# A change to a kernel

A Trainium2 kernel in raw Bass. Each change is traced through the code before it is run; then its result is given, and at the end why.

## The inputs

The reference program's inputs, by name, type and shape:

~~~text
x: float32 [4, 256, 256]
ctx_768: float32 [4, 4096, 192]
mask_BxS2_bf1: bool [4, 4096]
mask_BxS_bf1: bool [4, 256]
L0_xattn_Wq: float32 [256, 256]
L0_xattn_Wk: float32 [192, 256]
L0_xattn_Wv: float32 [192, 256]
L0_xattn_Wo: float32 [256, 256]
L0_attn_Wq: float32 [256, 512]
L0_attn_Wk: float32 [256, 512]
L0_attn_Wv: float32 [256, 512]
L0_attn_Wo: float32 [512, 256]
L0_ffn_gate_W: float32 [8, 256]
L0_ffn_gate_b: float32 [8]
L0_ffn_wi_W: float32 [1024, 256]
L0_ffn_wi_b: float32 [1024]
L0_ffn_wo_W: float32 [256, 1024]
L0_ffn_wo_b: float32 [256]
L0_ffn_lora_A: float32 [8, 4, 256]
L0_ffn_lora_B: float32 [8, 1024, 4]
L1_xattn_Wq: float32 [256, 128]
L1_xattn_Wk: float32 [192, 128]
L1_xattn_Wv: float32 [192, 256]
L1_xattn_W_film_in: float32 [256, 512]
L1_xattn_b_film_in: float32 [512]
L1_xattn_W_film_out: float32 [256, 512]
L1_xattn_b_film_out: float32 [512]
L1_xattn_g_norm_in: float32 [256]
L1_xattn_b_norm_in: float32 [256]
L1_xattn_g_norm_out: float32 [256]
L1_xattn_b_norm_out: float32 [256]
L1_xattn_g_ffn: float32 [256]
L1_xattn_b_ffn: float32 [256]
L1_xattn_W1: float32 [256, 1024]
L1_xattn_b1: float32 [1024]
L1_xattn_W2: float32 [1024, 256]
L1_xattn_b2: float32 [256]
L1_xattn_log_dt: float32 [256]
L1_xattn_A_re: float32 [256, 64]
L1_xattn_A_im: float32 [256, 64]
L1_xattn_C_re: float32 [256, 64]
L1_xattn_C_im: float32 [256, 64]
L1_xattn_D_skip: float32 [256]
L1_xattn_mod_gate: float32 []
L1_attn_Wq: float32 [256, 256]
L1_attn_bq: float32 [256]
L1_attn_Wk: float32 [256, 256]
L1_attn_bk: float32 [256]
L1_attn_Wv: float32 [256, 256]
L1_attn_bv: float32 [256]
L1_attn_Wp: float32 [256, 256]
L1_attn_bp: float32 [256]
L1_ffn_weight: float32 [256, 256]
L1_ffn_bias: float32 [256]
L1_ffn_delta_w: float32 [256, 8]
L1_ffn_delta_act: float32 [1]
~~~

## The kernel

This version passes the check below. Parts that the changes do not touch are left out, as marked.

~~~python
from contextlib import ExitStack, nullcontext
import numpy as np
import concourse.bass as bass
from concourse import mybir
F32 = mybir.dt.float32
BF16 = mybir.dt.bfloat16
I32 = mybir.dt.int32
U8 = mybir.dt.uint8
ALU = mybir.AluOpType
ACT = mybir.ActivationFunctionType
AX = mybir.AxisListType
NB, T, D, NK, CD = 4, 256, 256, 4096, 192
# ... lines 13 to 26 left out
    def up(self, key=None):
        self.n += self.step
        if key is not None:
            assert not self.counted or self.values[key] == self.n, key
            self.values[key] = self.n
        return self.sem, self.step
    def at(self, key):
        return self.sem, self.values[key] if self.counted else 1
    def now(self):
        return self.sem, self.n
# ... lines 37 to 55 left out
    def at(self, key):
        return self.aps[self.where[key]]
# ... lines 58 to 68 left out
    at = [0] * n
# ... lines 70 to 85 left out
def build(nc, dr, spec, out):
    ctx = ExitStack()
    with ctx:
        sigs = []
        held = {}
        def sig(name, step=1):
            s = Sig(ctx.enter_context(nc.semaphore(name)), step)
            sigs.append(s)
            return s
        def dsig(name):
            return sig("d_" + name, 16)
        names = [0]
        def sbt(c, name, shape, dt=F32):
            names[0] += 1
            return c.enter_context(nc.sbuf_tensor(f"{name}_{names[0]}", shape, dt))
        def pack(c, name, tile=None):
            n, items = spec[name]
            t = sbt(c, "pk_" + name, [128, n]) if tile is None else tile[:, 0:n]
            views = {}
            for k, (off, shape) in items.items():
                m = int(np.prod(shape))
                v = t[:, off:off + m]
                if len(shape) == 2:
                    v = v.rearrange("p (a b) -> p a b", a=shape[0])
                elif len(shape) == 3:
                    v = v.rearrange("p (a b c) -> p a b c", a=shape[0], b=shape[1])
                views[k] = v
            return t, views
        X = sbt(ctx, "X", [128, 2 * NB, 256])
# ... lines 115 to 120 left out
        t_const, cst = pack(ctx, "const")
# ... lines 122 to 146 left out
            return e.tensor_tensor(LNrs[:, i, :], LNve[:, i, :], cst["nhalf"], ALU.pow)
# ... lines 148 to 157 left out
        def two(ap, a=2):
            return ap.rearrange("p (a t) -> p a t", a=a)
        def row2(v, n=256):
            return v.rearrange("p (o n) -> p o n", o=1).broadcast_to([128, 2, n])
        def load(e, name, t, S):
            e.dma_start(t[:, :], dr["pk_" + name]).then_inc(*S.up(name))
        def stage_x0(c):
# ... lines 165 to 173 left out
            QS = [sbt(c, f"QS{i}", [100, 16, 256], BF16) for i in range(2)]
# ... lines 175 to 203 left out
            KG, NP, GI = sig("x0_key_low"), sig("x0_root"), sig("x0_pool_set")
# ... lines 205 to 269 left out
            def tensor(e):
# ... lines 271 to 424 left out
                def weighted(p, kt):
# ... lines 426 to 431 left out
                    acc = side.at(("acc", p))
# ... lines 433 to 493 left out
            def vector(e):
                def job(kind, b, *at):
# ... lines 496 to 577 left out
                    elif kind == "max":
                        g = at[0]
                        base = 33 * (4 * b + g)
                        rs = [ring.at(("max", b, g, j)) for j in range(2)]
                        if b + g > 0:
                            e.wait_ge(*max_rows(*divmod(4 * b + g - 1, 4)))
# ... lines 584 to 590 left out
                        with e.If_ne(reg["dve"], 1):
                            for u in range(32):
                                e.wait_ge(s_gp, base + u + 1)
                                e.tensor_reduce(MX[:, u // 4, u % 4:u % 4 + 1], rs[u % 2][:, :], AX.X, ALU.max).then_inc(s_gd, 1)
                            e.drain()
                            e.tensor_reduce(M8[:, :], MX[:, :, :], AX.X, ALU.max).then_inc(s_gd, 1)
                            e.wait_ge(s_gp, base + 33)
                            e.tensor_copy(MRW[:, :], rs[0][0:4, 0:256]).then_inc(s_gd, 1)
# ... lines 599 to 610 left out
                    elif kind == "tail":
                        g = at[0]
                        e.wait_ge(*TP.at((b, g)))
                        e.reciprocal(RC[:, :], side.at(("tail", b, g))[:, 0:256]).then_inc(*TC.up(("rc", b, g)))
# ... lines 615 to 618 left out
                    elif kind == "out":
                        xb = xrows(b)
                        e.wait_ge(*OP.at(b))
                        e.tensor_tensor(xb, two(side.at(("out", b))[:, :]), xb, ALU.add).then_inc(*XU.up(b))
# ... lines 623 to 631 left out
            def gpsimd(e):
                def job(kind, b, *at):
# ... lines 634 to 649 left out
                    elif kind == "q" and at[0] == 0:
                        if b == 0:
                            e.wait_ge(*LC.at("const"))
                        e.wait_ge(*QC.at(("ve", b)))
                        norm_root(e, 0).then_inc(*NP.up(b))
# ... lines 655 to 677 left out
                e.memset(VP[:, :, 0:272].rearrange("p k (h d) -> p k h d", d=17)[:, :, :, 16], 1.0).then_inc(*GI.up("ones"))
# ... lines 679 to 700 left out
            def sync(e):
# ... lines 702 to 738 left out
                e.dma_start(X[:, 0:2, :], xr[:, 0:2, :]).then_inc(*LX0.up("x0"))
# ... lines 740 to 752 left out
                e.dma_start(X[:, 2:8, :], xr[:, 2:8, :]).then_inc(*LX.up("x"))
# ... lines 754 to 760 left out
        def stage_hla(c):
# ... lines 762 to 770 left out
            M, V, S, NP = sig("hla_product"), sig("hla_masked"), sig("hla_copy"), sig("hla_root")
            order = woven([29] * NB, lag=2)
            def place(s):
                if s < 6:
                    return ("norm", "xt", "q", "k", "kn", "vn")[s], None
                if s < 26:
                    return "abcde"[(s - 6) % 5], (s - 6) // 5
                return ("f", "out", "add")[s - 26], 3
# ... lines 779 to 883 left out
            def scalar(e):
                for b, s in order:
# ... lines 886 to 891 left out
                    if step == "xt":
# ... lines 893 to 895 left out
                        acopy(e, XT[:, :, :], two(bank.at(("xt", b))[:, :])).then_inc(*S.up(("xt", b)))
                    elif step == "q":
                        e.wait_ge(*M.at(("q", b)))
                        acopy(e, QT[:, :, :], two(ring.at(("q", b))[:, :], 4)).then_inc(*S.up(("qt", b)))
                    elif step in ("kn", "vn"):
                        e.wait_ge(*M.at((step, b)))
                        acopy(e, (KN if step == "kn" else VN)[:, :, :], two(ring.at((step, b))[:, :])).then_inc(*S.up((step, b)))
# ... lines 903 to 908 left out
                    elif step == "e":
                        e.wait_ge(*M.at(("ut", b, i)))
                        acopy(e, UN[:, :, :], two(bank.at(("ut", b, i))[:, 0:256])).then_inc(*S.up(("un", b, i)))
            def vector(e):
                def causal(nm, b, i, mask, dst):
                    for g in range(2):
                        src = two(ring.at((nm, b, i, g))[:, :])[:, :, 0:384]
                        e.wait_ge(*M.at((nm, b, i, g)))
                        e.tensor_tensor(dst[:, 2 * g:2 * g + 2, :], src, row2(mask, 384), ALU.mult).then_inc(*V.up((nm, b, i, g)))
                e.wait_ge(*LH.at("hla"))
                for b, s in order:
                    XN, KT, A, Mq, Bm = (nb[nm, b % 2] for nm in ("XN", "KT", "A", "Mq", "Bm"))
                    step, i = place(s)
                    if step == "norm":
                        norm_stats(e, b % 2, xrows(b), V, ("ve", b))
                        e.wait_ge(*NP.at(b))
                        norm_apply(e, b % 2, xrows(b), XN, V, ("xn", b))
                    elif step == "k":
                        e.wait_ge(*M.at(("k", b)))
                        e.tensor_copy(KT[:, :, :], two(ring.at(("k", b))[:, :], 4)).then_inc(*V.up(("kt", b)))
# ... lines 929 to 936 left out
                    elif step == "add":
                        e.wait_ge(*M.at(("out", b)))
                        e.tensor_tensor(xrows(b), two(bank.at(("out", b))[:, :]), xrows(b), ALU.add).then_inc(*V.up(("x", b)))
            def gpsimd(e):
                for b, s in order:
                    if s == 0:
                        e.wait_ge(*V.at(("ve", b)))
                        norm_root(e, b % 2).then_inc(*NP.up(b))
# ... lines 945 to 970 left out
        def stage_moe(c, x1a):
# ... lines 972 to 989 left out
            M, V, S, NP, GZ, LW = sig("moe_product"), sig("moe_vector"), sig("moe_inter"), sig("moe_root"), sig("moe_zero"), dsig("w_moe")
# ... lines 991 to 1014 left out
            def tensor(e):
                for kind, *at in plan:
                    if kind == "keys":
                        if at[1] == 0:
                            e.wait_ge(*LA.at("x1a"))
# ... lines 1020 to 1081 left out
            def scalar(e):
                for kind, *at in plan:
# ... lines 1084 to 1099 left out
                    elif kind == "moe":
                        b, s = at
                        i = b % 2
                        if s == 1:
# ... lines 1104 to 1106 left out
                            acopy(e, XT[i][:, :, :], two(bank.at(("xt", b))[:, :])).then_inc(*S.up(("xt", b)))
# ... lines 1108 to 1116 left out
            def vector(e):
# ... lines 1118 to 1131 left out
                def table(nm, fh, part):
# ... lines 1133 to 1135 left out
                    if part == 0:
                        e.wait_ge(*V4.now())
                        e.tensor_copy(B[:, :, 0], z["b0"][:, fs] if nm == "u" else ws["vb"].broadcast_to([128, 128])).then_inc(*V4.up())
                        if nm == "v":
                            e.tensor_copy(A[:, fs, 0], ws["va"].broadcast_to([128, 128])).then_inc(*V4.up())
# ... lines 1141 to 1155 left out
                for kind, *at in plan:
                    if kind == "s4d" and at[0] == "setup":
# ... lines 1158 to 1165 left out
                        e.reciprocal(z["den"], z["den"]).then_inc(*V4.up())
# ... lines 1167 to 1181 left out
                    elif kind == "s4d" and at[0] == "table":
                        nm, fh, part = at[1:]
# ... lines 1184 to 1193 left out
                    elif kind == "moe":
# ... lines 1195 to 1197 left out
                        if s == 0:
                            norm_stats(e, i, xb, V, ("ve", b))
                            e.wait_ge(*NP.at(b))
                            norm_apply(e, i, xb, XN[i], V, ("xn", b))
                        elif s == 2:
# ... lines 1203 to 1208 left out
                            e.tensor_reduce(mx[:, :, 0], oh, AX.X, ALU.max).then_inc(*V.up())
                            e.wait_ge(*V.now())
                            e.tensor_tensor(oh, oh, m1.broadcast_to([128, 2, 8]), ALU.is_equal).then_inc(*V.up())
# ... lines 1212 to 1214 left out
                            e.tensor_reduce(mx[:, :, 0], oh, AX.X, ALU.max).then_inc(*V.up())
                            e.wait_ge(*V.now())
                            e.tensor_tensor(oh, oh, m1.broadcast_to([128, 2, 8]), ALU.is_equal).then_inc(*V.up())
                            e.wait_ge(*V.now())
                            for k in range(2):
                                ins = e.tensor_tensor(lm[:, k, :].rearrange("p (e r) -> p e r", r=4), lg[:, k, 8:40].rearrange("p (e r) -> p e r", r=4),
                                                      lg[:, k, 0:8].rearrange("p (e o) -> p e o", o=1).broadcast_to([128, 8, 4]), ALU.mult)
# ... lines 1222 to 1227 left out
                        elif s == 7:
                            e.wait_ge(*M.at(("out", b)))
                            e.tensor_tensor(xb, two(bank.at(("out", b))[:, :]), xb, ALU.add).then_inc(*V.up(("add", b)))
                            e.wait_ge(*V.now())
                            e.tensor_tensor(xb, xb, row2(w["wob"]), ALU.add).then_inc(*V.up(("x", b)))
            def gpsimd(e):
# ... lines 1234 to 1236 left out
                for kind, *at in plan:
                    if kind == "moe" and at[1] == 0:
                        e.wait_ge(*V.at(("ve", at[0])))
                        norm_root(e, at[0] % 2).then_inc(*NP.up(at[0]))
                    elif kind == "s4d" and at[0] == "setup":
                        e.wait_ge(*W4.at("s4d"))
                        e.wait_ge(*V4.at("pi"))
                        for h in range(2):
                            by = ws["lp"][:, 4 * h:4 * h + 4].rearrange("p (k o) -> p k o", o=1).broadcast_to([128, 4, 256])
                            x = z["pi"].rearrange("p (o d) -> p o d", o=1).broadcast_to([128, 4, 256])
# ... lines 1247 to 1268 left out
            def sync(e):
                load(e, "x1a", x1a[0], LA)
                load(e, "moe", t_moe, LW)
                load(e, "s4d", t_s4, W4)
                for kind, *at in plan:
                    if kind == "keys":
                        keys["sync"](e, *at)
                    elif kind == "s4d" and at[0] == "store":
                        e.wait_ge(*V4.at(("kb", 3)))
# ... lines 1278 to 1284 stand in the diff
            K1, MRT = OV[:, 0:NK], OV[:, NK:NK + NK // 2].bitcast(BF16)
            SC = [sbt(c, f"SC{i}", [128, 2, NK]) for i in range(2)]
            PM = [sbt(c, f"PM{i}", [128, NK]) for i in range(3)]
            ACC = [sbt(c, f"ACC{i}", [128, NK]) for i in range(2)]
            CN = [sbt(c, f"CN{i}", [128, 4, 192]) for i in range(2)]
            AT = [sbt(c, f"AT{i}", [128, 4, 128]) for i in range(2)]
            QT = [sbt(c, f"QT{i}", [128, 256]) for i in range(2)]
            MV = sbt(c, "MV", [128, 2 * NB, 2])
            RSD = sbt(c, "RSD", [128, 2 * NB])
            XN = sbt(c, "XN", [128, 2, 256])
            XT = two(AT[0][:, :, :].rearrange("p a b -> p (a b)"))
            CA = sbt(c, "CA", [128, 256])
            BST = CA[:, 0:48].rearrange("p (a s) -> p a s", s=6)
            T8 = [sbt(c, f"T8{i}", [128, 2, 40]) for i in range(2)]
            SM = [sbt(c, f"SM{i}", [128, 2, 4]) for i in range(3)]
            ON1, NG1 = sbt(c, "ON1", [128, 1]), sbt(c, "NG1", [128, 1])
            ONB = sbt(c, "ONB", [128, 128], BF16)
# ... lines 1302 to 1307 left out
            FLAG, NMAX, SUM, REC = range(4)
            NP = 4 * NB
            M, S, V, G = sig("x1_product"), sig("x1_copy"), sig("x1_select"), sig("x1_sum")
            QV, MRV, GI = sig("x1_query"), sig("x1_mask_row"), sig("x1_pool_set")
            LM1, MUL, MRD = dsig("text_mask"), dsig("x1_mask"), dsig("x1_mask_rows")
            CNL = [dsig(f"cn{i}") for i in range(2)]
            reg = held
            def place(p):
                return p // 4, p % 4 // 2, p % 2
# ... lines 1317 to 1321 left out
                return None, ()
            def rekey(n):
                return n // 4 + 1 if n % 4 == 3 and n // 4 + 1 < NB else None
# ... lines 1325 to 1333 stand in the diff
                    for sg, k in free:
                        e.wait_ge(*sg.at(k))
                    e.wait_ge(*QV.at(("xn", b)))
# ... lines 1337 to 1345 left out
                def flag(p):
# ... lines 1347 to 1350 left out
                    mm(e, ps[0:1, 0:1], SM[p % 3][:, 0, FLAG:FLAG + 1], ON1[:, :], True, False)
                    mm(e, ps[0:1, 0:1], SM[p % 3][:, 1, FLAG:FLAG + 1], ON1[:, :], False, True).then_inc(*M.up(("f", p)))
                def scores(p, ch):
                    b, k, hp = place(p)
                    cs = slice(ch * 512, ch * 512 + 512)
# ... lines 1356 to 1363 left out
                    for n in range(2):
                        r = 32 * (2 * hp + n)
                        mm(e, ps[:, n * 512:n * 512 + 512], ONB[r:r + 1, :], MRT[r:r + 1, cs], True, False)
                    for n in range(2):
                        rows = slice(32 * (2 * hp + n), 32 * (2 * hp + n) + 32)
                        ins = mm(e, ps[:, n * 512:n * 512 + 512], QT[b % 2][rows, 128 * k:128 * k + 128], K1[rows, cs], False, True)
                    ins.then_inc(*M.up(("s", p, ch)))
                def turn(m, g):
# ... lines 1372 to 1379 stand in the diff
                def product(m, g):
                    if g == 0:
                        for sg, k in bank.take(("acc", m), hold=True)[1]:
# ... lines 1383 to 1385 left out
                    for i in range(4):
                        ins = mm(e, bank.at(("acc", m))[:, 0:192], AT[g % 2][:, i, :], CN[g % 2][:, i, :], g == 0 and i == 0, g == 7 and i == 3)
                    ins.then_inc(*M.up(("c", m, g)))
                    if g == 7:
                        bank.release(("acc", m), (S, ("cs", m)))
                e.wait_ge(*QV.at("ones"))
                q_turn(0)
                q_product(0)
                for n in range(NP + 4):
                    if 0 <= n - 2 < NP:
# ... lines 1396 to 1402 left out
                    for ch in range(8):
                        if n < NP:
# ... lines 1405 to 1414 left out
            def scalar(e):
                def q_turned(b):
# ... lines 1417 to 1419 left out
                    acopy(e, XT[:, :, :], two(bank.at(("xt", b))[:, :])).then_inc(*S.up(("xt", b)))
                def q_copy(b):
                    e.wait_ge(*M.at(("q", b)))
                    acopy(e, QT[b % 2][:, :], bank.at(("q", b))[:, 0:256]).then_inc(*S.up(("q", b)))
# ... lines 1424 to 1430 stand in the diff
                    if ch == 0 and p >= 2:
                        e.wait_ge(*V.at(("sel", p - 2, 1)))
                    e.wait_ge(*M.at(("s", p, ch)))
                    acopy(e, SC[p % 2][:, :, ch * 512:ch * 512 + 512], two(ring.at(("s", p, ch))[:, :])).then_inc(*S.up(("sc", p, ch)))
                def turned(m, g):
# ... lines 1436 to 1442 left out
                    acopy(e, AT[g % 2][:, :, :], two(bank.at(("t", m, g))[:, :], 4)).then_inc(*S.up(("t", m, g)))
                def done(m):
                    if m == 0:
                        e.wait_ge(*QV.at("m1"))
                    e.wait_ge(*M.at(("c", m, 7)))
                    e.activation(CS[:, m, :], bank.at(("acc", m))[:, 0:192], ACT.Copy, scale=M1F[:, m:m + 1]).then_inc(*S.up(("cs", m)))
                q_turned(0)
                q_copy(0)
                for n in range(NP + 4):
                    nb_, kb_ = query(n), rekey(n)
                    m, gs = context(n)
                    if 0 <= n - 2 < NP:
                        weigh(n - 2, 1)
# ... lines 1456 to 1460 left out
                    for ch in range(8):
                        if n < NP:
                            copy(n, ch)
                        if ch == 1 and nb_ is not None:
                            q_copy(nb_)
                        if kb_ is not None and ch % 2 == 1:
                            keys["scalar"](e, kb_, ch - 1)
# ... lines 1468 to 1474 stand in the diff
            def vector(e):
# ... lines 1476 to 1483 stand in the diff
                    ins.then_inc(*QV.up(("xn", b)))
                def mask(b):
                    e.wait_ge(*MUL.at(b))
                    if b > 0:
                        e.wait_ge(*MRD.at(b - 1))
                    e.tensor_scalar(MR[:, :], MU[:, :], -1.0, BIG1, ALU.add, ALU.mult).then_inc(*MRV.up(b))
                def candidates(p, h, g):
# ... lines 1491 to 1494 left out
                    e.max(CA[:, g * 8:g * 8 + 8], SC[p % 2][:, h, g * 128:g * 128 + 128]).then_inc(*V.up())
                def top(p, h):
                    t8, fl = T8[p % 2][:, h, :], SM[p % 3][:, h, FLAG:FLAG + 1]
                    e.wait_ge(*V.now())
                    e.tensor_reduce(fl, CA[:, :].rearrange("p (g n) -> p g n", n=8)[:, :, 7], AX.X, ALU.max).then_inc(*V.up())
                    e.max(t8[:, 0:8], CA[:, :]).then_inc(*V.up())
                    e.wait_ge(*V.now())
                    e.tensor_scalar(SM[p % 3][:, h, NMAX:NMAX + 1], t8[:, 0:1], -RS, None, ALU.mult).then_inc(*V.up(("nm", p, h)))
# ... lines 1503 to 1510 left out
                def check(p):
                    sc, t8, fi = SC[p % 2], T8[p % 2], FI[p % 2]
# ... lines 1513 to 1527 left out
                            e.memset(t8[:, h, 31:32], 0.5)
                            e.drain()
                def select(p, h):
# ... lines 1531 to 1560 stand in the diff
                    if query(n) is not None:
                        q_norm(query(n))
                    for h in range(2):
                        for g in range(32):
                            if 0 <= n - 1 < NP:
                                candidates(n - 1, h, g)
                            if h == 0 and g == 15 and 0 <= n - 2 < NP:
                                check(n - 2)
                                select(n - 2, 0)
# ... lines 1570 to 1584 stand in the diff
                        if by_vector(p, h):
                            continue
                        pm, sm, acc = PM[(2 * p + h) % 3][:, :], SM[p % 3], ACC[k]
                        rc = sm[:, h, REC:REC + 1]
                        e.wait_ge(*V.at(("sel", p, h)))
                        if p + h == 0:
                            e.wait_ge(*GI.now())
                        e.tensor_tensor(rc, sm[:, h, SUM:SUM + 1], NG1[:, :], ALU.pow).then_inc(*G.up())
                        if hp + h == 0:
                            if b > 0:
                                e.wait_ge(*M.at(("t", 2 * (b - 1) + k, 7)))
                            e.wait_ge(*G.now())
                            e.tensor_scalar(acc[:, :], pm, rc, 0.25, ALU.mult, ALU.mult).then_inc(*G.up(("sum", p, h)))
                        else:
                            e.wait_ge(*G.now())
                            e.tensor_scalar(pm, pm, rc, 0.25, ALU.mult, ALU.mult).then_inc(*G.up())
                            e.wait_ge(*G.now())
                            e.tensor_tensor(acc[:, :], acc[:, :], pm, ALU.add).then_inc(*G.up(("sum", p, h)))
            def sync(e):
# ... lines 1604 to 1621 left out
                for n in range(NP + 4):
                    if n % 4 == 2 and n // 4 + 1 < NB:
                        mask_in(n // 4 + 1)
                    if n % 4 == 0 and 0 < n < NP:
# ... lines 1626 to 1630 left out
                        if rekey(n) is not None:
                            keys["sync"](e, rekey(n), ch)
                        if m is not None and ch in (2, 4):
                            context_in(m, gs[1 + ch // 2])
# ... lines 1635 to 1644 stand in the diff
            nb = {}
            for i in range(2):
                for nm, sh in (("XN", [128, 2, 256]), ("FI", [128, 2, 512]), ("FO", [128, 2, 512]), ("u", [128, 2, 256]),
# ... lines 1648 to 1654 stand in the diff
                e.wait_ge(*LB.at("x1b"))
                e.wait_ge(*KLD.at("kl"))
                for kt in range(4):
                    for lt in range(2):
                        ins = mm(e, ps[:, kt * 256:kt * 256 + 256], w["F"][:, lt, kt * 128:kt * 128 + 128], KL[:, lt, :], lt == 0, lt == 1)
                ins.then_inc(*M.up("kf"))
                for b, s in order:
# ... lines 1662 to 1729 left out
                    elif s == 11:
                        ps, free = bank.take(("h", b), (V, ("h", b)))
                        for sg, k in free:
                            e.wait_ge(*sg.at(k))
                        e.wait_ge(*S.at(("in", b, 1)))
                        for k in range(2):
                            for ff in range(8):
# ... lines 1737 to 1743 stand in the diff
                    if s == 0:
                        if b >= 2:
                            e.wait_ge(*M.at(("c2", b - 2)))
                        e.wait_ge(*M.at(("ct", b)))
                        acopy(e, CTT[0:96, :, :], two(bank.at(("ct", b))[0:96, :])).then_inc(*S.up(("ctt", b)))
                        if b >= 2:
                            e.wait_ge(*V.at(("y", b - 2)))
# ... lines 1751 to 1756 stand in the diff
                        ins.then_inc(*S.up(("ht", b)))
                    elif s in (9, 10):
                        f2 = s - 9
# ... lines 1760 to 1766 left out
            def vector(e):
# ... lines 1768 to 1770 left out
                def first_norm(b):
                    norm_stats(e, b % 2, xrows(b), V, ("ve0", b))
                    e.wait_ge(*G.at(("rs0", b)))
                    norm_apply(e, b % 2, xrows(b), nb["XN", b % 2], V, ("xn", b))
                def second_norm(b):
                    e.wait_ge(*V.at(("xn", b)))
                    norm_stats(e, b % 2, nb["XN", b % 2], V, ("ve1", b))
                    e.wait_ge(*G.at(("rs1", b)))
# ... lines 1779 to 1786 left out
                e.tensor_copy(KF[:, :, :], two(ring.at("kf")[:, :], 4)).then_inc(*V.up("kf"))
                kre, kim = (row2(KF[:, 2 * h:2 * h + 2, :].rearrange("p a n -> p (a n)"), 512) for h in range(2))
                for b, s in order:
# ... lines 1790 to 1796 left out
                    elif s == 2:
                        if b == 0:
                            e.wait_ge(*LC1.at("x1c"))
# ... lines 1800 to 1803 left out
                        link(FI, two(ring.at(("fin", b))[:, :]), row2(w["finb"], 512), ALU.add, ("fin", b))
                    elif s == 3:
# ... lines 1806 to 1808 left out
                        e.tensor_tensor(FO, two(ring.at(("fout", b))[:, :]), row2(w["foutb"], 512), ALU.add).then_inc(*V.up(("fout", b)))
# ... lines 1810 to 1812 left out
                    elif s == 5:
                        xf = two(ring.at(("xf", b))[:, :])
# ... lines 1815 to 1820 left out
                    elif s == 6:
                        e.wait_ge(*M.at(("y", b)))
                        e.wait_ge(*V.at(("sk", b)))
                        e.tensor_tensor(u, two(bank.at(("y", b))[:, :]), CT2, ALU.add).then_inc(*V.up(("y", b)))
# ... lines 1825 to 1829 left out
                        e.wait_ge(*G.at(("rs2", b)))
# ... lines 1831 to 1835 left out
                    elif s == 12:
                        e.wait_ge(*M.at(("h", b)))
                        e.wait_ge(*G.at(("b2", b)))
                        e.tensor_tensor(XQ, two(bank.at(("h", b))[:, :]), XQ, ALU.add).then_inc(*V.up(("h", b)))
                        e.wait_ge(*V.now())
                        norm_stats(e, i, XQ, V, ("ve3", b))
                        e.wait_ge(*G.at(("rs3", b)))
# ... lines 1843 to 1845 left out
                        e.wait_ge(*G.at(("xb", b)))
                        link(xb, xb, HN, ALU.add, ("x", b))
            def gpsimd(e):
                def root(q, b):
                    e.wait_ge(*V.at((f"ve{q}", b)))
                    norm_root(e, b % 2).then_inc(*G.up((f"rs{q}", b)))
                for b, s in order:
# ... lines 1853 to 1857 left out
                    elif s == 8:
                        e.wait_ge(*V.at(("hn", b | 1)))
                        e.tensor_tensor(XQ, XQ, row2(w["b2"]), ALU.add).then_inc(*G.up(("b2", b)))
                        e.tensor_tensor(xrows(b), xrows(b), row2(w["bo"]), ALU.add).then_inc(*G.up(("xb", b)))
                    elif s in (9, 10) and b + 2 < NB:
                        root(s - 9, b + 2)
# ... lines 1864 to 1870 stand in the diff
        def stage_a1(c, views, wq):
            w = views
            SP4 = [R[0][:, 0:512], R[0][:, 512:1024], R[1][:, 0:512], R[1][:, 512:1024]]
# ... lines 1874 to 1881 left out
            M, V, S, G = sig("a1_product"), sig("a1_vector"), sig("a1_copy"), sig("a1_pool")
            NU = 4 * NB
            parts = (slice(0, 128), slice(128, 384))
# ... lines 1885 to 1897 left out
            QM, QV, QS, QN = sig("q_product"), sig("q_vector"), sig("q_copy"), sig("q_root")
# ... lines 1899 to 1912 left out
            def tensor(e):
# ... lines 1914 to 1939 left out
                def scores(u):
# ... lines 1941 to 1945 left out
                    if u == 0:
                        e.wait_ge(*G.at("cm"))
# ... lines 1948 to 1995 left out
                def q_turn(b):
# ... lines 1997 to 1999 left out
                    e.wait_ge(*QV.at(("cq", b)))
# ... lines 2001 to 2010 left out
                e.wait_ge(*LL["a1"].at("a1"))
# ... lines 2012 to 2032 left out
            def scalar(e):
                def xt(b):
# ... lines 2035 to 2037 left out
                    acopy(e, buf("XT", b)[:, :, :], two(bank.at(("xt", b))[:, :])).then_inc(*S.up(("xt", b)))
                def turned(u, n):
# ... lines 2040 to 2042 left out
                    acopy(e, buf("PT", u)[:, :, n * 128:n * 128 + 128], two(bank.at(("pt", u, n))[:, :], 4)).then_inc(*S.up(("pt", u, n)))
# ... lines 2044 to 2053 left out
                def q_turned(b):
# ... lines 2055 to 2058 left out
                    acopy(e, dst[:, :, :], two(bank.at(("qx", b))[:, :])).then_inc(*QS.up(("xt", b)))
# ... lines 2060 to 2089 left out
            def vector(e):
                def piece(b, p):
                    xb = xrows(b)
                    if p == "norm":
                        norm_stats(e, b % 2, xb, V, ("ve", b))
                        e.wait_ge(*G.at(("rs", b)))
# ... lines 2096 to 2112 left out
                    elif p == "v":
# ... lines 2114 to 2116 left out
                        e.tensor_tensor(buf("VN", b)[:, :, 0:256], two(bank.at(("v", b))[:, :]), row2(w["bv"]), ALU.add).then_inc(*V.up(("v", b)))
                def ts(o, x, s1, s2, o1, o2=None, key=None):
                    e.wait_ge(*QV.now())
                    ins = e.tensor_scalar(o, x, s1, s2, o1) if o2 is None else e.tensor_scalar(o, x, s1, s2, o1, o2)
                    ins.then_inc(*QV.up(key))
                def tt(o, x, y, op, key=None):
                    e.wait_ge(*QV.now())
                    e.tensor_tensor(o, x, y, op).then_inc(*QV.up(key))
                def bc(v, k):
                    return v[:, k, :].rearrange("p (n o) -> p n o", o=1).broadcast_to([128, 8, 32])
                def quantise(b, s):
# ... lines 2128 to 2131 left out
                    if s == 0:
                        e.wait_ge(*V.at(("x", b)))
                        e.wait_ge(*QV.now())
# ... lines 2135 to 2137 left out
                    elif s == 1:
                        if b == "w":
                            e.wait_ge(*LL["qf"].at("qf"))
                        else:
                            e.wait_ge(*QV.at(("xn", b)))
                        for k in range(2):
                            ins = e.tensor_reduce(AM[:, k, :], xv[:, k, :, :], AX.X, ALU.max, apply_absolute_value=True)
                        ins.then_inc(*QV.up(("am", b)))
# ... lines 2146 to 2158 left out
                        e.wait_ge(*QV.now())
                        e.reciprocal(RCP[:, :, :], SCL[:, :, :]).then_inc(*QV.up())
                        if b != "w":
                            e.wait_ge(*QM.at(("xt", b - 2 if b >= 2 else "w")))
                        e.wait_ge(*QV.now())
                        for k in range(2):
                            ins = e.tensor_tensor(CQ[:, k, :].rearrange("p (n k) -> p n k", k=32), xv[:, k, :, :], bc(RCP, k), ALU.mult)
                        ins.then_inc(*QV.up())
# ... lines 2167 to 2174 left out
                    elif s == 3:
                        tt(CQ[:, :, :], CQ[:, :, :], PW[:, :, :], ALU.add)
                        tt(CQ[:, :, :], CQ[:, :, :], PW[:, :, :], ALU.subtract)
                        e.wait_ge(*QV.now())
# ... lines 2179 to 2181 left out
                        ins.then_inc(*QV.up(("cq", b)))
                def q_added(b):
                    xb = xrows(b)
                    e.wait_ge(*QM.at(("y", b)))
                    e.tensor_tensor(xb, two(bank.at(("qy", b))[:, :]), xb, ALU.add).then_inc(*QV.up(("y", b)))
                e.wait_ge(*LL["a1"].at("a1"))
                for b, p in begin:
                    piece(b, p)
                for u in range(NU + 1):
# ... lines 2191 to 2196 left out
                    if u < NU:
                        if u >= 2:
                            e.wait_ge(*S.at(("ex", u - 2, 1)))
                        for g in range(2):
                            ps = two(R[g][:, :])
                            e.wait_ge(*M.at(("s", u, g)))
                            for k in range(2):
                                ins = e.tensor_reduce(buf("MX", u)[:, k, 2 * g:2 * g + 2], ps[:, :, parts[k]], AX.X, ALU.max, negate=True)
# ... lines 2205 to 2208 left out
                        e.reciprocal(buf("SU", u)[:, :, :], buf("SU", u)[:, :, :]).then_inc(*V.up(("rc", u)))
                        e.wait_ge(*V.at(("rc", u)))
                        for k in range(2):
                            part = buf("PS", u)[:, :, parts[k]]
                            by = buf("SU", u)[:, k, :].rearrange("p (n o) -> p n o", o=1).broadcast_to(list(part.shape))
                            e.tensor_tensor(part, part, by, ALU.mult).then_inc(*V.up(("sc", u, k)))
# ... lines 2215 to 2221 left out
            def added(e, b):
                xb = xrows(b)
                e.wait_ge(*M.at(("out", b)))
                e.tensor_tensor(xb, two(bank.at(("out", b))[:, :]), xb, ALU.add).then_inc(*V.up(("out", b)))
                e.wait_ge(*V.now())
                e.tensor_tensor(xb, xb, row2(w["bp"]), ALU.add).then_inc(*V.up(("x", b)))
            def gpsimd(e):
                def root(b):
                    e.wait_ge(*V.at(("ve", b)))
                    norm_root(e, b % 2).then_inc(*G.up(("rs", b)))
# ... lines 2232 to 2234 left out
                e.wait_ge(*LL["a1"].at("a1"))
                e.tensor_copy(CMB[:, :], w["cm"]).then_inc(*G.up("cm"))
                def q_root(b):
                    e.wait_ge(*QV.at(("ve", b)))
                    norm_root(e, 2 + b % 2).then_inc(*QN.up(b))
                def q_bias(b):
                    e.wait_ge(*QV.at(("y", b)))
# ... lines 2242 to 2259 left out
                    e.dma_start(dram_rows(out[b]), xrows(b)).then_inc(*LO.up(b))
                e.wait_ge(*LO.at(NB - 1))
            return dict(tensor=tensor, vector=vector, scalar=scalar, gpsimd=gpsimd, sync=sync, slots=(proj, bank))
# ... lines 2263 to 2268 stand in the diff
        with ExitStack() as c:
            stages.append(stage_x0(c))
        with ExitStack() as c:
            stages.append(stage_hla(c))
        KL = sbt(ctx, "KL", [128, 2, 256])
        x1a = pack(ctx, "x1a")
        with ExitStack() as c:
# ... lines 2276 to 2285 stand in the diff
            for n, st in enumerate(stages):
                st["tensor"](e)
                if n < len(stages) - 1:
                    stage_end(e, "tensor", n)
        def vector(e):
            for n, st in enumerate(stages):
                st["vector"](e)
                if n < len(stages) - 1:
                    stage_end(e, "vector", n)
        def scalar(e):
            for n, st in enumerate(stages):
                st["scalar"](e)
                if n < len(stages) - 1:
                    stage_end(e, "scalar", n)
        def gpsimd(e):
            for n, st in enumerate(stages):
                st["gpsimd"](e)
                if n < len(stages) - 1:
                    stage_end(e, "gpsimd", n)
        def sync(e):
            for n, st in enumerate(stages):
                st["sync"](e)
                if n < len(stages) - 1:
# ... lines 2309 to 2313 left out
        for st in stages:
# ... lines 2315 to 2317 left out
        block = ctx.enter_context(nc.Block())
# ... lines 2319 to 2323 left out
def host_layout(I):
# ... lines 2325 to 2394 left out
    a1 = {k: I["L1_attn_" + k] for k in ("Wq", "bq", "Wk", "bk", "Wv", "bv", "Wp", "bp")}
# ... lines 2396 to 2439 left out
~~~

## The check

Each version is built for the chip and then run in the instruction-level simulator with its race detector on. The run must end, and the outputs must be finite and agree with the reference within bounds. A version can fail by a data race, a semaphore race, a deadlock, NaN or inf, wrong values, a read of memory that it has not written, or a refusal by the build. The simulator fills memory that was never written with NaN and refuses most reads of bytes that still belong to an earlier tile.

## Change 1, to the kernel above

~~~diff
--- before.py
+++ after.py
@@ -1278,7 +1278,7 @@
                         for a in range(16):
                             e.dma_start(KL[16 * (a % 8):16 * (a % 8) + 16, a // 8, :], Kb[a:a + 1, :, :]).then_inc(*KLD.up("kl" if a == 15 else None))
             return dict(tensor=tensor, vector=vector, scalar=scalar, gpsimd=gpsimd, sync=sync, slots=(ring, bank))
-        def stage_x1a(c, x1a):
+        def stage_x1a(c, x1a, t_x1c):
             w = x1a[1]
             ring, bank = Slots(R[0:2]), Slots([B2[0], B2[1], R[2][:, 0:512], R[2][:, 512:1024]])
             keys = key_projection(c, w, bank)
@@ -1325,9 +1325,9 @@
             def query(n):
                 return n // 4 + 1 if n % 4 == 1 and n // 4 + 1 < NB else None
             def by_vector(p, h):
-                return p == NP - 1 or p == NP - 2 and h == 1
-            def summed(p):
-                return (V if by_vector(p, 1) else G).at(("sum", p, 1))
+                return p == NP - 1
+            def summed(p, k):
+                return V.at(("sum", p, 1, k)) if by_vector(p, 1) else G.at(("sum", p, 1))
             def tensor(e):
                 def q_turn(b):
                     ps, free = bank.take(("xt", b), (S, ("xt", b)))
@@ -1372,8 +1372,8 @@
                     ps, free = bank.take(("t", m, g), (S, ("t", m, g)))
                     for sg, k in free:
                         e.wait_ge(*sg.at(k))
-                    if g == 0:
-                        e.wait_ge(*summed(2 * m + 1))
+                    if g % 4 == 0:
+                        e.wait_ge(*summed(2 * m + 1, g // 4))
                     for i in range(4):
                         ins = tr(e, ps[:, i * 128:i * 128 + 128], ACC[m % 2][:, (4 * g + i) * 128:(4 * g + i) * 128 + 128])
                     ins.then_inc(*M.up(("t", m, g)))
@@ -1424,7 +1424,7 @@
                 def weigh(p, h):
                     i = 2 * p + h
                     if i >= 3:
-                        e.wait_ge(*(V if by_vector(*divmod(i - 3, 2)) else G).at(("sum", *divmod(i - 3, 2))))
+                        e.wait_ge(*G.at(("sum", *divmod(i - 3, 2))))
                     e.wait_ge(*V.at(("nm", p, h)))
                     e.activation(PM[i % 3][:, :], SC[p % 2][:, h, :], ACT.Exp, bias=SM[p % 3][:, h, NMAX:NMAX + 1], scale=RS).then_inc(*S.up(("e", p, h)))
                 def copy(p, ch):
@@ -1468,7 +1468,9 @@
                             keys["scalar"](e, kb_, ch)
                         if m is not None and ch in (3, 5):
                             turned(m, gs[2 + (ch - 3) // 2])
-                    if 0 <= n - 1 < NP:
+                        if n == 1 and ch == 4:
+                            weigh(0, 0)
+                    if 1 <= n - 1 < NP:
                         weigh(n - 1, 0)
                     if m is not None and gs[3] == 7:
                         done(m)
@@ -1476,8 +1478,7 @@
                 def q_norm(b):
                     if b > 0:
                         e.wait_ge(*M.at(("xt", b - 1)))
-                    else:
-                        e.wait_ge(*G.at("rs"))
+                    e.wait_ge(*G.at(("rs", min(b, 1))))
                     for k in range(2):
                         a = 2 * b + k
                         ins = e.tensor_scalar(XN[:, k, :], X[:, a, :], MV[:, a, 0:1], RSD[:, a:a + 1], ALU.subtract, ALU.mult)
@@ -1531,30 +1532,37 @@
                     pm = PM[(2 * p + h) % 3]
                     e.scalar_tensor_tensor(pm[:, :], SC[p % 2][:, h, :], T8[p % 2][:, h, 31:32], pm[:, :], ALU.is_ge, ALU.mult,
                                            accum_out=SM[p % 3][:, h, SUM:SUM + 1]).then_inc(*V.up(("sel", p, h)))
-                def add(p, h):
-                    sm, acc = SM[p % 3], ACC[place(p)[1]]
-                    rc = sm[:, h, REC:REC + 1]
-                    e.wait_ge(*V.now())
-                    e.tensor_scalar(rc, sm[:, h, SUM:SUM + 1], 4.0, None, ALU.mult).then_inc(*V.up())
-                    e.wait_ge(*V.now())
-                    e.reciprocal(rc, rc).then_inc(*V.up())
-                    e.wait_ge(*V.now())
-                    if h == 1 and p == NP - 2:
-                        e.wait_ge(*G.at(("sum", p, 0)))
-                    e.scalar_tensor_tensor(acc[:, :], PM[(2 * p + h) % 3][:, :], rc, acc[:, :], ALU.mult, ALU.add).then_inc(*V.up(("sum", p, h)))
+                def add():
+                    p = NP - 1
+                    sm, acc = SM[p % 3], ACC[1]
+                    for h in range(2):
+                        rc = sm[:, h, REC:REC + 1]
+                        e.wait_ge(*V.at(("sel", p, h)))
+                        e.tensor_scalar(rc, sm[:, h, SUM:SUM + 1], 4.0, None, ALU.mult).then_inc(*V.up())
+                        e.wait_ge(*V.now())
+                        e.reciprocal(rc, rc).then_inc(*V.up())
+                    e.wait_ge(*G.at(("sum", p - 1, 1)))
+                    for k in range(2):
+                        part = slice(k * NK // 2, (k + 1) * NK // 2)
+                        for h in range(2):
+                            e.wait_ge(*V.now())
+                            e.scalar_tensor_tensor(acc[:, part], PM[(2 * p + h) % 3][:, part], sm[:, h, REC:REC + 1], acc[:, part], ALU.mult, ALU.add).then_inc(*V.up(("sum", p, h, k)))
+                def stats(n, a0, a1):
+                    for a in range(a0, a1):
+                        e.bn_stats(BST[:, a, :], X[:, a, :]).then_inc(*QV.up())
+                    e.wait_ge(*QV.now())
+                    for a in range(a0, a1):
+                        e.bn_aggr(MV[:, a, :], BST[:, a, :]).then_inc(*QV.up())
+                    e.wait_ge(*QV.now())
+                    e.tensor_scalar(RSD[:, a0:a1], MV[:, a0:a1, 1], 1e-5, None, ALU.add).then_inc(*QV.up(("ve", n)))
+                stats(0, 0, 2)
+                e.memset(ON1[:, :], 1.0).then_inc(*QV.up())
+                e.memset(ONB[:, :], 1.0).then_inc(*QV.up("ones"))
+                q_norm(0)
+                mask(0)
                 e.wait_ge(*LM1.at("m1"))
                 e.tensor_copy(M1F[:, :], M1U[:, :]).then_inc(*QV.up("m1"))
-                for a in range(2 * NB):
-                    e.bn_stats(BST[:, a, :], X[:, a, :]).then_inc(*QV.up())
-                e.wait_ge(*QV.now())
-                for a in range(2 * NB):
-                    e.bn_aggr(MV[:, a, :], BST[:, a, :]).then_inc(*QV.up())
-                e.wait_ge(*QV.now())
-                e.tensor_scalar(RSD[:, :], MV[:, :, 1], 1e-5, None, ALU.add).then_inc(*QV.up("ve"))
-                e.memset(ON1[:, :], 1.0).then_inc(*QV.up())
-                e.memset(ONB[:, :], 1.0).then_inc(*QV.up("ones"))
-                mask(0)
-                q_norm(0)
+                stats(1, 2, 2 * NB)
                 for n in range(NP + 4):
                     if n % 4 == 3 and n // 4 + 1 < NB:
                         mask(n // 4 + 1)
@@ -1570,15 +1578,13 @@
                                 select(n - 2, 1)
                         if 0 <= n - 1 < NP:
                             top(n - 1, h)
-                    if n == NP:
-                        add(NP - 2, 1)
-                    elif n == NP + 1:
-                        add(NP - 1, 0)
-                        add(NP - 1, 1)
+                    if n == NP + 1:
+                        add()
             def gpsimd(e):
                 e.memset(NG1[:, :], -1.0).then_inc(*GI.up())
-                e.wait_ge(*QV.at("ve"))
-                e.tensor_tensor(RSD[:, :], RSD[:, :], cst["nhalf"][:, 0:1].broadcast_to([128, 2 * NB]), ALU.pow).then_inc(*G.up("rs"))
+                for n, a0, a1 in ((0, 0, 2), (1, 2, 2 * NB)):
+                    e.wait_ge(*QV.at(("ve", n)))
+                    e.tensor_tensor(RSD[:, a0:a1], RSD[:, a0:a1], cst["nhalf"][:, 0:1].broadcast_to([128, a1 - a0]), ALU.pow).then_inc(*G.up(("rs", n)))
                 for p in range(NP):
                     b, k, hp = place(p)
                     for h in range(2):
@@ -1635,10 +1641,12 @@
                     if n == NP:
                         e.wait_ge(*M.at(("s", NP - 1, 7)))
                         load(e, "x1b", OV[:, 0:spec["x1b"][0]], LB)
+                    if n == NP + 1:
+                        e.wait_ge(*V.at(("sel", NP - 2, 1)))
+                        load(e, "x1c", t_x1c, LC1)
             return dict(tensor=tensor, vector=vector, scalar=scalar, gpsimd=gpsimd, sync=sync, slots=(ring, bank))
-        def stage_x1b(c, late):
+        def stage_x1b(c, late, w2):
             w = dict(pack(c, "x1b", OV)[1])
-            t_x1c, w2 = pack(c, "x1c")
             w.update(w2)
             ring, bank = Slots(R), Slots(B2)
             KF = sbt(c, "KF", [128, 4, 256])
@@ -1648,7 +1656,7 @@
                                ("CT2", [128, 2, 256]), ("CTT", [128, 2, 256]), ("XR", [128, 2, 512]), ("XI", [128, 2, 512]), ("YF", [128, 4, 256]),
                                ("XQ", [128, 2, 256]), ("HN", [128, 2, 256]), ("HT", [128, 2, 256]), ("IT", [128, 8, 256])):
                     nb[nm, i] = sbt(c, f"{nm}{i}", sh)[:, :, :]
-            M, V, S, G, LC1 = sig("x1b_product"), sig("x1b_vector"), sig("x1b_copy"), sig("x1b_pool"), dsig("w_x1c")
+            M, V, S, G = sig("x1b_product"), sig("x1b_vector"), sig("x1b_copy"), sig("x1b_pool")
             order = woven([14] * NB)
             def tensor(e):
                 ps, free = ring.take("kf", (V, "kf"))
@@ -1737,7 +1745,6 @@
                                 ins = mm(e, ps[:, k * 256:k * 256 + 256], IT[:, ff, k * 128:k * 128 + 128], w["W2"][:, ff, :], ff == 0, ff == 7)
                         ins.then_inc(*M.up(("h", b)))
             def scalar(e):
-                e.wait_ge(*LC1.at("x1c"))
                 for b, s in order:
                     i = b % 2
                     CT2, CTT, HT, IT = (nb[nm, i] for nm in ("CT2", "CTT", "HT", "IT"))
@@ -1751,6 +1758,8 @@
                         e.wait_ge(*M.at(("c2", b)))
                         acopy(e, CT2, two(bank.at(("c2", b))[:, :])).then_inc(*S.up(("c2", b)))
                     elif s == 8:
+                        if b == 0:
+                            e.wait_ge(*LC1.at("x1c"))
                         e.wait_ge(*M.at(("ht", b)))
                         for k in range(2):
                             ins = e.activation(HT[:, k, :], two(bank.at(("ht", b))[:, :])[:, k, :], ACT.Identity, bias=w["bfc"][:, k:k + 1], scale=w["gfc"][:, k:k + 1])
@@ -1864,7 +1873,6 @@
                     elif s == 12:
                         root(3, b)
             def sync(e):
-                load(e, "x1c", t_x1c, LC1)
                 for nm, (t, _) in late.items():
                     load(e, nm, t, LL[nm])
             return dict(tensor=tensor, vector=vector, scalar=scalar, gpsimd=gpsimd, sync=sync, slots=(ring, bank))
@@ -2263,6 +2271,7 @@
         LH, LA, LB, LO = dsig("w_hla"), dsig("w_x1a"), dsig("w_x1b"), dsig("out")
         LL = {nm: dsig("w_" + nm) for nm in ("a1", "qf")}
         KM1, KC1, KLD = sig("x1_key_product"), sig("x1_key_copy"), dsig("kernel")
+        LC1 = dsig("w_x1c")
         CT1 = [dsig(f"x1_ct{i}") for i in range(2)]
         OV = sbt(ctx, "OV", [128, 6144])
         stages = []
@@ -2276,10 +2285,13 @@
             stages.append(stage_moe(c, x1a))
         CS = sbt(ctx, "CS", [128, 2 * NB, 192])
         with ExitStack() as c:
-            stages.append(stage_x1a(c, x1a))
+            t_x1c = pack(c, "x1c")[0]
+        with ExitStack() as c:
+            stages.append(stage_x1a(c, x1a, t_x1c))
+        x1c = pack(ctx, "x1c")[1]
         late = {nm: pack(ctx, nm) for nm in ("a1", "qf")}
         with ExitStack() as c:
-            stages.append(stage_x1b(c, late))
+            stages.append(stage_x1b(c, late, x1c))
         with ExitStack() as c:
             stages.append(stage_a1(c, late["a1"][1], late["qf"][1]))
         def tensor(e):
~~~

### Trace

Step 1. Hunks in order.
- `stage_x1a` takes `t_x1c`.
- `by_vector` now covers only p = 15; `summed(p, k)` gains a half index; `turn` waits at g = 0 and g = 4.
- `weigh` waits only on G; `weigh(0, 0)` moves to n = 1, ch = 4.
- `q_norm` waits `("rs", min(b, 1))`; the statistics split into rows 0:2 and 2:8 (BST, MV, RSD); vector preamble reordered.
- `add` handles only p = 15, in two halves of ACC[1]; gpsimd does two pow operations.
- sync of x1a loads x1c at n = 17; x1b loses its pack, its load and scalar's early LC1 wait, which moves to s == 8, b == 0.
- `LC1` moves to build scope; x1c is packed once in a closed stack before x1a and once on ctx after it.

Step 2. Statistics. `stats(0, 0, 2)` writes BST 0 and 1, waits QV.now(), writes MV, waits again, writes RSD[:, 0:2] and raises ("ve", 0). Gpsimd waits for it, runs pow in place on two columns and raises ("rs", 0). `q_norm(0)` waits ("rs", 0) and reads MV and RSD columns 0 and 1. Then `stats(1, 2, 8)` touches rows 2 to 7 only, so it cannot collide with q_norm(0). Gpsimd pow on 2:8 follows ("ve", 1). q_norm(1), (2) and (3) wait ("rs", 1). No remaining user of the old keys is printed. The broadcasts are [128, 2] and [128, 6], matching the slices.

Step 3. BST lies in CA[:, 0:48]. Could candidates(0, 0, 0) overwrite it while bn_aggr still reads? The second `e.wait_ge(*QV.now())` inside stats(1) stands between bn_aggr and everything later on the vector queue, so those reads are complete.

Step 4. Can the preamble cycle? Vector: stats(0), memsets, q_norm(0) on rs0, mask(0) on MUL, LM1, then stats(1). Gpsimd needs only ve0 for rs0 and ve1 for rs1. Tensor needs "ones" and ("xn", 0), both before LM1. The initial sync loads are left out; nothing printed makes a mask or LM1 load depend on ve1. No cycle appears in the printed code.

Step 5. Early weigh. At n = 1 scalar has finished copy(0, 0..7) and copy(1, 0..4), then waits V ("nm", 0, 0). Vector at n = 1 runs q_norm(1), needing M ("xt", 0) and rs1, then the 32 candidates on SC[0] half 0 and top(0, 0). None needs copy(1, 5) or later. Tensor may stall on its ring, but the vector chain does not need it. At the loop end `1 <= n - 1` skips n = 1, so (0, 0) is issued once; n = 2 gives weigh(1, 0), and n = 16 gives weigh(15, 0). Every p keeps one call for h = 0.

Step 6. PM reuse. i = 3 waits G sum (0, 0); i = 30 waits divmod(27) = (13, 1); i = 31 waits (14, 0). All belong to gpsimd, since only p = 15 goes to vector. Gpsimd handles (14, 1) through the else branch: hp = 0, h = 1, waiting V ("sel", 14, 1), scaling PM[2] and adding to ACC[1]. No missing key results.

Step 7. The new `add` for p = 15 writes SM[0][:, h, REC] before its G wait. Does gpsimd still use that slot for p = 12? weigh(15, 0) waits G (13, 1), which follows all of p = 12 on that counted signal; selection of p = 15 consumes that exponential. The wait before `select` is in omitted lines, but sel(15, 0) has to follow e(15, 0) for its PM operand. The chain scalar to vector then orders the REC write after the old reads.

Step 8. Accumulation order. After both reciprocals, `e.wait_ge(*G.at(("sum", p - 1, 1)))` orders ACC[1] after gpsimd. Then k = 0: h = 0 and h = 1 on columns 0:2048, each behind V.now(); k = 1 does the same on 2048:4096. The first V.now() covers both REC values. The factor 1 / (4 sum) is kept.

Step 9. Transposes. m = 7 asks summed(15, 0) at g = 0 and summed(15, 1) at g = 4. g = 3 reads up to column (12 + 3) * 128 + 128 = 2048, exactly the first half; g = 4 starts at 2048. For m < 7 both waits resolve to G sum (2m + 1, 1). Every needed half is complete, as ("sum", 15, 1, k) follows h = 0 of the same half.

Step 10. The x1c bytes. The temporary stack is closed, so stage_x1a allocates from the same start; after x1a closes, the ctx pack begins there too with the same size. Stages emit instructions after their stacks close, so using a handle from a closed stack is no new kind of access. Nothing allocated on ctx stands between the three openings, so write and read addresses agree under stack allocation.

Step 11. Which x1a data does the load overwrite? First whatever `key_projection(c, ...)` allocates (its body is left out), then SC[0] of 2 * 4096 * 4 = 32768 bytes. Sync waits V ("sel", 14, 1). SC[0] last holds p = 14: candidates, check and select(14, 0) precede that point on the vector queue, the counted signal includes them, and weigh(14, 1) precedes sel. No copy(16) exists. The last rekey is n = 11, long before p = 14. Would x1c reach SC[1], still read for p = 15? Its spec is omitted; W2 needs 2048 elements, and the printed vectors b2 and bo at 256 stay far below 8192. The total cannot be formed exactly, so this remains a risk.

Step 12. Does the wait block sync? Vector n = 16 issues sel(14, 1), needing scalar n = 16 and earlier context loads, all issued before sync reaches the end of n = 17. Later context loads for m = 7 follow it without circular need.

Step 13. The removed scalar wait in x1b. Scalar s == 8 reads bfc and gfc; the new wait stands before it at b = 0. Vector has its own wait at s == 2. Gpsimd reads b2 and bo after V hn, which follows the vector wait. Tensor reads W2 after S ("in", b, 1), after s == 8. Earlier tensor products, c2 after ctt among them, once inherited the early wait; their weights' pack is not printed. A load issued at n = 17 also has the rest of x1a to finish. No printed line reads x1c ahead of a wait.

Step 14. Space. x1b holds the same set as before. Stage a1 now also carries x1c on ctx; its total cannot be formed. The semaphore count is unchanged.

Step 15. No fault follows from the printed lines. The riskiest access is the x1c DMA over SC[0], closed by `e.wait_ge(*V.at(("sel", NP - 2, 1)))`. Remaining doubts are the size of x1c, early tensor reads in x1b, and room in a1. The forecast is a pass.

Verdict before the run: it passes the check (chance of passing: 77 in 100).

### Result

The version read memory that it had not written, or went out of bounds.

~~~text
RuntimeError: Attempt to read data for sbuf tensor pk_x1c_158 (id: 163) accessed memory that's potentially conflicting with
  - pk_x1c_124 (line 100, 
~~~

## Trying a fix

The message says that a read through `pk_x1c_158` met bytes that conflict with `pk_x1c_124`; it is cut after "line 100", the `sbuf_tensor` call in `sbt`. The change packs x1c twice: `t_x1c = pack(c, "x1c")[0]` before x1a and `x1c = pack(ctx, "x1c")[1]` after it. `sync` loads through the first handle, 124, but stage x1b reads views of the second, 158. Step 10 showed that the addresses agree, which is not enough: the simulator also minds which tensor the bytes belong to, and no instruction writes through 158. A repair must load and read through one tensor that stays reserved through x1b. The `ctx` pack has that lifetime. `sync(e)` runs after all stages are built, so it can use that handle as a late-bound name of `build`.

~~~diff
--- before.py
+++ after.py
@@ -1279,5 +1279,5 @@
                             e.dma_start(KL[16 * (a % 8):16 * (a % 8) + 16, a // 8, :], Kb[a:a + 1, :, :]).then_inc(*KLD.up("kl" if a == 15 else None))
             return dict(tensor=tensor, vector=vector, scalar=scalar, gpsimd=gpsimd, sync=sync, slots=(ring, bank))
-        def stage_x1a(c, x1a, t_x1c):
+        def stage_x1a(c, x1a):
             w = x1a[1]
             ring, bank = Slots(R[0:2]), Slots([B2[0], B2[1], R[2][:, 0:512], R[2][:, 512:1024]])
@@ -2286,8 +2286,6 @@
         CS = sbt(ctx, "CS", [128, 2 * NB, 192])
         with ExitStack() as c:
-            t_x1c = pack(c, "x1c")[0]
-        with ExitStack() as c:
-            stages.append(stage_x1a(c, x1a, t_x1c))
-        x1c = pack(ctx, "x1c")[1]
+            stages.append(stage_x1a(c, x1a))
+        t_x1c, x1c = pack(ctx, "x1c")
         late = {nm: pack(ctx, nm) for nm in ("a1", "qf")}
         with ExitStack() as c:
~~~

The DMA and the x1b reads now name one tensor, and its `ctx` reservation begins where the temporary one did, so the load still lands on bytes that x1a has finished with. `t_x1c` is bound before `sync(e)` runs. Space and semaphore counts do not grow. What remains is a second fault behind the first: an early x1b read in a left-out line without an `LC1` wait, or x1c reaching live x1a bytes. A pass is likely. Chance of passing: 82 in 100.

The patched version passed the check.

The pass confirms that one owner for the load and the reads satisfies the check; the patched version was not run on a chip. If both packs shared a start, the accesses are the same as before, so the patch only quiets the check. It adds no wait and gives up no overlap or other part of the change. Step 10 "showed that the addresses agree" only under stack allocation; the allocator is not printed.

## Why change 1 failed

The rule, from the check: most reads have to find bytes written as their own tensor, not bytes left by an earlier one. The kernel before the change was safe because `stage_x1b` loaded and read through a single `pack(c, "x1c")`.

A chip has no tensor names. If both packs start at the same address, it would read the loaded weights, and only the checker objects. No chip run shows this.

The trace in hindsight. Step 10 went wrong. It said that "using a handle from a closed stack is no new kind of access" and that "write and read addresses agree under stack allocation". The first overlooks that writing through one tensor and reading through another is new. The second answers an address question, while the check also asks which tensor owns the bytes.

The split was printed: `pack` calls `sbt` when `tile is None`, and `names[0] += 1` gives each call a new name. So was the contrast: x1b's own weights are loaded into `OV` and viewed through `OV`.

Step 15 named the right load but closed only its overwrite of `SC[0]`. It did not ask under which name the bytes are read, so its "No fault follows from the printed lines" and its forecast of a pass were wrong. The open doubts about size, early reads and room did not prevent a pass in the patched version, which also keeps x1c in `ctx` through a1.

To carry over. Where one part of a kernel writes bytes that another part reads, as with a prefetch moved ahead of its stage, check that the write target and the read views come from one allocation, not merely that two allocations land on the same bytes. Ordering waits cannot close that question under this checker.
